# A change to a kernel

A Trainium2 kernel in raw Bass. Each change is traced through the code before it is run; then its result is given, and at the end why.

## The kernel

This version passes the check below. Parts that the changes do not touch are left out, as marked.

~~~python
from contextlib import ExitStack
import concourse.bass as bass
from concourse import mybir
ALU = mybir.AluOpType
ACT = mybir.ActivationFunctionType
F32 = mybir.dt.float32
F32R = mybir.dt.float32r
I32 = mybir.dt.int32
AX_X = mybir.AxisListType.X
P = 128
B = 16
D = 256
# ... lines 13 to 20 left out
GROUPS = B // 2
GT = 2 * P
# ... lines 23 to 26 left out
SELF, CROSS, FF, L1 = "self", "cross", "ff", "l1"
KIND = [SELF, CROSS, FF, L1, CROSS, SELF, CROSS, FF]
LAST = len(KIND) - 1
L1PH = KIND.index(L1)
# ... lines 31 to 46 left out
HIDDEN_BIAS = {2: "L0_xattn_ff_bp", 7: "L3_xattn_bp"}
Q_SCALE = [HD ** -0.5, HD ** -0.5, None, None, 1.0, HD ** -0.5, HD ** -0.5, None]
V_SCALE = [1.0, 1.0, None, None, HD ** -0.5, 1.0, 1.0, None]
UNITS = 4
# ... lines 51 to 59 stand in the diff
    return ph <= LAST and KIND[ph] in (SELF, CROSS)
LOOP = 2
def later(ph, g, left, n):
    return (ph, g + n) if left >= n else (ph + 1, n - left - 1)
def projected(ph, g, left):
    after = later(ph, g, left, 1)
    return after if attends(ph) and attends(after[0]) else None
def prepared(ph, g, left):
    if attends(ph):
        after = later(ph, g, left, 2)
        return after if attends(after[0]) or left == 1 else None
    if KIND[ph] == L1:
        return (ph, g + 2) if left >= 2 else None if left else (ph + 1, 0)
# ... lines 73 to 88 stand in the diff
    if KIND[ph] == L1:
# ... lines 90 to 99 stand in the diff
for _p in range(LAST + 1):
    G_BASE.append(_n + opening_uses(_p))
    _n = G_BASE[-1] + (GROUPS - 2) * body_uses(_p, LOOP) + body_uses(_p, 1) + body_uses(_p, 0)
G_BASE.append(_n)
assert all(n % 2 == 0 for n in G_BASE)
def uses_before(ph, g):
    if isinstance(g, int) and g == GROUPS - 1:
        return G_BASE[ph] + (GROUPS - 2) * body_uses(ph, LOOP) + body_uses(ph, 1)
    return G_BASE[ph] + g * body_uses(ph, LOOP)
def halves_before(ph, g):
    if isinstance(g, int):
        return uses_before(ph, g) // 2
    return G_BASE[ph] // 2 + g * (body_uses(ph, LOOP) // 2)
def quads_before(ph, g):
    return GROUPS * before(QUADS, ph) + g * QUADS[ph]
def quads_behind(ph, g):
    return quads_before(ph, g) + QUADS[ph]
def o_before(ph, g):
# ... lines 118 to 123 stand in the diff
    return 2 * norms_before(ph, 0 if KIND[ph] == L1 else g)
def build(nc, t, out):
    with ExitStack() as ctx:
        def sb(name, shape, dt=F32):
            return ctx.enter_context(nc.sbuf_tensor(name, shape, dt))
        def sem(name):
            return ctx.enter_context(nc.semaphore(name))
        X = sb("X", [P, B, D])
        XB = sb("XB", [P, 2, D])
        WAh, WAl = sb("WAh", [P, 6 * CH], F32R), sb("WAl", [P, 6 * CH], F32R)
        WBh, WBl = sb("WBh", [P, 2 * CH], F32R), sb("WBl", [P, 2 * CH], F32R)
        raw = sb("raw", [P, 8 * CH])
        big = sb("big", [P, 8 * CH])
        Oh, Ol = sb("Oh", [P, 2 * CH], F32R), sb("Ol", [P, 2 * CH], F32R)
# ... lines 138 to 143 stand in the diff
        PT = sb("PT", [P, 2, 4 * P])
        ident = sb("ident", [P, P])
        bo_rows = sb("bo_rows", [P, 9, D])
        norm_cols = sb("norm_cols", [P, len(NORMS), 2, 2])
# ... lines 148 to 159 left out
        GE, Uf = Pr[:, :, 0:GT], Pr[:, :, GT:2 * GT]
        TT = big[:, 8 * GT:20 * GT].rearrange("p (m n) -> p m n", m=12)
        cA = big[:, 20 * GT:21 * GT]
        cB = big[:, 21 * GT:23 * GT].rearrange("p (b e n) -> p b e n", b=2, e=2)
        cU = big[:, 0:2 * GT].rearrange("p (b n) -> p b n", b=2)
        R1, R2, R3 = sb("R1", [P, 2, D]), sb("R2", [P, 2, D]), sb("R3", [P, 2, D])
        mask_row = big[0:1, 24 * GT:24 * GT + B * P].bitcast(I32)
        mask_tile = WBh[:, 12 * P:12 * P + GT]
# ... lines 168 to 185 left out
        params_loaded = sem("params_loaded")
        first_loaded = [sem(f"first_loaded_{w}") for w in "qkvo"]
        raw_loaded = sem("raw_loaded")
        big_loaded = sem("big_loaded")
# ... lines 190 to 195 stand in the diff
        second_split = sem("second_split")
        cb_zeroed = sem("cb_zeroed")
        wa_rounded, wa_split = sem("wa_rounded"), sem("wa_split")
        wb_rounded, wb_split = sem("wb_rounded"), sem("wb_split")
        g_full = sem("g_full")
        m_full, merged = sem("m_full"), sem("merged")
        g_drained = [sem("g_drained0"), sem("g_drained1")]
# ... lines 203 to 206 left out
        cu_copied = sem("cu_copied")
# ... lines 208 to 232 left out
        def rows_of(ph):
            w = [t[n] for n in WEIGHTS[ph]]
            if KIND[ph] == FF:
# ... lines 236 to 238 left out
            if KIND[ph] == L1:
# ... lines 240 to 245 left out
            for n in (1, 2):
                to = raw[:, 2 * n * CH:(2 * n + 2) * CH].rearrange("p (c n) -> p c n", c=2)
                if KIND[ph] == SELF:
# ... lines 249 to 254 left out
        RAW_DMAS = [{SELF: 4, CROSS: 8, FF: 2, L1: 4}[k] for k in KIND]
# ... lines 256 to 261 left out
        def stacked(ph, c):
            return KIND[ph] == CROSS and c in (3, 5)
        PARAMS = 2
        def gh_due(ph, g, tiles):
            return GROUPS * 8 * sum(k == FF for k in KIND[:ph]) + 8 * g + tiles
        def o_parts(O, o):
            return O[:, :].rearrange("p (b n) -> p b n", b=2)[:, :, o * GT:(o + 1) * GT]
        def product_parts(W, n):
# ... lines 270 to 274 left out
                return [(to[:, :, h * P:(h + 1) * P], of[:, :, 0:P]),
                        (to[:, :, CH + h * DB:CH + (h + 1) * DB], of[:, :, P:DC])]
            at = 2 * NA + H1 * D + (h // 2) * D
            parts = [(W[:, 2 * NA + h * D:2 * NA + (h + 1) * D], ps[:, 0:D])]
# ... lines 279 to 284 stand in the diff
        def opens(g):
            return isinstance(g, int) and g == 0
        def opened(count):
            return not (isinstance(count, int) and count == 0)
        def groups(eng, body, ph, first=True):
            if first:
                body(ph, 0, LOOP)
            with eng.Fori(1, GROUPS - 2) as g:
                body(ph, g, LOOP)
            body(ph, GROUPS - 2, 1)
            body(ph, GROUPS - 1, 0)
        @block.sync
        def _(sp):
            def load_weights(ph):
                for to, src in rows_of(ph):
                    sp.dma_start(to, src).then_inc(raw_loaded, 16)
            def load_context(ph, g):
                n = context_preps_before(ph, g)
                src = t["ctx_768"][bass.ds(2 * g, 2), :, :].rearrange("b p n -> p b n")
                if ph == L1PH and not opens(g):
# ... lines 305 to 320 stand in the diff
                                 X[:, bass.ds(2 * g, 2), :]).then_inc(stored, 16)
            xs = t["x"].rearrange("b p n -> p b n")
            sp.dma_start(X[:, 0:2, :], xs[:, 0:2, :]).then_inc(x_loaded, 16)
            for n, ((to, src), loaded) in enumerate(zip(rows_of(0), first_loaded)):
                sp.dma_start(to, src).then_inc(loaded, 16)
                if n == 1:
                    sp.dma_start(X[:, 2:4, :], xs[:, 2:4, :]).then_inc(x_second_loaded, 16)
# ... lines 328 to 334 stand in the diff
                    if KIND[ph] != L1:
                        sp.wait_ge(wa_split, wa_due(ph, A_CHUNKS[ph]))
                        sp.wait_ge(wb_split, wb_due(ph, B_CHUNKS[ph]))
                    load_weights(ph + 1)
                if ph + 1 == L1PH:
                    sp.wait_ge(m_full, merges_before(ph, 0))
                    sp.dma_start(raw_v1[:, 0, :], t["L1_xattn_Wv"][0:P, :]).then_inc(big_loaded, 16)
                    sp.dma_start(raw_v1[0:DB, 1, :], t["L1_xattn_Wv"][P:DC, :]).then_inc(big_loaded, 16)
                    sp.dma_start(raw_v1[DB:P, 1, :], t["L1_xattn_Wv"][P:DC, :]).then_inc(big_loaded, 16)
                    sp.dma_start(raw_o1, t["L1_xattn_Wo"].rearrange("(c p) n -> p c n", p=P)).then_inc(big_loaded, 16)
                if ph == L1PH:
                    load_context(ph, 0)
                    sp.wait_ge(pre_turned, H1)
                    load_weights(ph + 1)
                    sp.wait_ge(pre_full, 2 * H1)
                    sp.dma_start(mask_row, t["mask_BxS2_if1"].rearrange("b n -> (b n)").unsqueeze(0)).then_inc(mask_loaded, 16)
                groups(sp, body, ph, not attends(ph))
            sp.wait_ge(stored, 16 * GROUPS)
        @block.gpsimd
        def _(pool):
# ... lines 355 to 368 left out
            def body(ph, g, left):
# ... lines 370 to 372 left out
                if KIND[ph] != L1:
                    if opened(merges_before(ph, g)):
                        pool.wait_ge(merged, merges_before(ph, g))
                    if ph == L1PH + 1:
                        pool.wait_ge(post_done, B if left == 0 else B - 2)
                    pool.tensor_tensor(XB[:, :, :], X[:, bass.ds(2 * g, 2), :],
                                       bo_rows[:, ph:ph + 1, :].to_broadcast([P, 2, D]), ALU.add).then_inc(xb_ready, 1)
                if KIND[ph] == FF:
                    for m in range(8):
                        pool.wait_ge(gh_done, gh_due(ph, g, m + 1))
                        pool.tensor_tensor(Ol[:, m * GT:(m + 1) * GT], Uf[:, m % 4, :],
                                           Oh[:, m * GT:(m + 1) * GT].bitcast(F32), ALU.subtract).then_inc(gl_done, 1)
# ... lines 385 to 396 left out
        def _(act):
# ... lines 398 to 407 left out
            def turn_x_batch(ph, b, use, k):
                act.wait_ge(g_full, use + 1)
                x_part(ph, b, psG[k])
            def x_part(ph, b, ps):
                if KIND[ph] == L1:
                    act.activation(hTh[:, :, b * P:(b + 1) * P], ps[:, 0:GT].rearrange("p (c n) -> p c n", c=2),
                                   ACT.Copy).then_inc(x_turned, 1)
                    return
                for c in range(2):
# ... lines 417 to 436 stand in the diff
                for h in range(4):
                    ins = act.activation(Pr[:, i % 4, h * P:(h + 1) * P], scores[:, h * P:(h + 1) * P], ACT.Exp,
                                         bias=negmax[:, i % 4, h:h + 1], accum_out=esum[:, i % 4, h:h + 1])
                ins.then_inc(exp_done, 1)
# ... lines 441 to 444 left out
            def drain_q(ph, u, use, k=0):
                act.wait_ge(g_full, use + 1)
                act.activation(Q[:, 2 * u:2 * u + 2, :], psG[k][:, :].rearrange("p (f n) -> p f n", f=2),
                               ACT.Copy, scale=Q_SCALE[ph]).then_inc(g_drained[k], 1)
# ... lines 449 to 451 left out
            def drain_k(u, use):
                act.wait_ge(g_full, use + 1)
                act.activation(K[:, 2 * u:2 * u + 2, :], psG[1][:, :].rearrange("p (f n) -> p f n", f=2),
                               ACT.Copy).then_inc(g_drained[1], 1)
            def drain_v(ph, half, use):
                act.wait_ge(g_full, use + 1)
                act.activation(V[:, 1, half * 512:(half + 1) * 512], psG[1][:, :], ACT.Copy,
                               scale=V_SCALE[ph]).then_inc(g_drained[1], 1)
            def project(ph, use):
                for u in range(4):
# ... lines 462 to 464 left out
                    if ph and u != 1:
                        act.wait_ge(g_full, G_BASE[ph] - opening_uses(ph))
# ... lines 467 to 469 left out
                if KIND[ph] == CROSS:
                    turn_second(ph)
                drain_k(3, use + 7)
                for i in range(3):
                    exps(ph, 0, i, psS[i])
# ... lines 475 to 481 stand in the diff
                    drain_v(ph, 1, use + 11)
            def attention(ph, g, left):
                ub, proj, nxt = uses_before(ph, g), projected(ph, g, left), prepared(ph, g, left)
                p0 = 12 if proj else 0
                for u in range(2):
                    if proj and opens(g):
# ... lines 488 to 495 left out
                    elif proj and left == 0:
# ... lines 497 to 504 left out
                    elif proj:
# ... lines 506 to 521 left out
                if left == 1:
                    act.wait_ge(raw_loaded, raw_due(ph + 1))
                    act.wait_ge(g_full, ub + 8)
# ... lines 525 to 532 left out
                if proj:
                    exps(*proj, 0, psS[0])
                    exps(*proj, 1, psS[1])
                    drain_v(proj[0], 1, ub + 11)
# ... lines 537 to 544 stand in the diff
                nxt, ub = prepared(ph, g, left), uses_before(ph, g)
                bias = hid_cols[:, list(HIDDEN_BIAS).index(ph), :]
                if opens(g):
                    act.wait_ge(params_loaded, 16 * PARAMS)
                def gate(m):
# ... lines 550 to 552 left out
                    act.activation(GE[:, m % 4, :], hidden_ps[m % 4][:, GT:2 * GT], ACT.Gelu,
                                   bias=bias[:, 8 + m:9 + m]).then_inc(gelu_done, 1)
                def round_hidden(m):
                    act.wait_ge(hidden_done, gh_due(ph, g, m + 1))
                    act.activation(Oh[:, m * GT:(m + 1) * GT], Uf[:, m % 4, :], ACT.Copy).then_inc(gh_done, 1)
                if opens(g):
# ... lines 559 to 570 left out
            def reassociated(ph, g, left):
                nxt, ub, qb = prepared(ph, g, left), uses_before(ph, g), quads_before(ph, g)
                at = l1_order(left).index
                def round_u(i):
# ... lines 575 to 578 left out
                    act.activation(U[:, CH + j * GT:CH + (j + 1) * GT], psO[1][:, 0:GT], ACT.Copy).then_inc(o_rounded, 1)
# ... lines 580 to 597 left out
                if left == 0:
                    for c in range(3):
                        round_chunk(ph + 1, c)
                    turn_x_batch(nxt[0], 0, ub + at("X0"), 1)
                if left:
# ... lines 603 to 611 stand in the diff
                if left:
# ... lines 613 to 619 stand in the diff
            def drain_t(u, use, k):
                act.wait_ge(g_full, use + 1)
                act.activation(TT[:, 2 * u:2 * u + 2, :], psG[k][:, :].rearrange("p (m n) -> p m n", m=2),
                               ACT.Copy, scale=D1 ** -0.5).then_inc(g_drained[k], 1)
# ... lines 624 to 628 left out
            bodies = {SELF: attention, CROSS: attention, FF: mlp, L1: reassociated}
# ... lines 630 to 635 left out
            for ph in range(len(KIND)):
                if KIND[ph] == L1:
# ... lines 638 to 643 left out
                                act.wait_ge(pre_full, n - 1)
                            act.activation(Pr[:, 2 * s, :], psS[s][:, :], ACT.Copy).then_inc(pre_q, 1)
                        if n >= 1:
                            round_product(n - 1)
# ... lines 648 to 654 stand in the diff
                    exps(ph, 0, 0, l1_ps[0])
                if attends(ph) and opening_uses(ph):
                    project(ph, G_BASE[ph] - context_uses(ph) - 12)
                groups(act, bodies[KIND[ph]], ph)
        @block.vector
        def _(dve):
            def moments_part(step, done, st, m, y, a, c, e, n):
# ... lines 662 to 666 left out
                elif n == 1:
# ... lines 668 to 671 left out
                elif n == 2:
                    dve.wait_ge(step, done + 6)
                    dve.tensor_tensor(e, c[:, 0, :], c[:, 1, :], ALU.add).then_inc(step, 1)
                elif n == 3:
                    dve.wait_ge(step, done + 7)
                    dve.tensor_scalar(a[:, 0, :].bitcast(I32), e.bitcast(I32), 1, None, ALU.logical_shift_right).then_inc(step, 1)
                elif n == 4:
                    dve.wait_ge(step, done + 8)
                    dve.tensor_scalar(y[:, 0, :].bitcast(I32), a[:, 0, :].bitcast(I32), -1.0, MAGIC, ALU.mult, ALU.add).then_inc(step, 1)
                else:
# ... lines 682 to 685 left out
                    elif at == 1:
# ... lines 687 to 690 left out
            def norm_part(ph, g, n):
                done = LN_STEPS * norms_before(ph, g)
                if KIND[ph] == L1:
                    if n == 0:
                        for b in range(2):
                            dve.tensor_copy(Z[:, b:b + 1, :], X[:, bass.ds(2 * g + b, 1), :]).then_inc(z_ready, 1)
                elif n == 0:
                    for b in range(2):
                        dve.bn_stats(stats[:, b, :], X[:, bass.ds(2 * g + b, 1), :].rearrange("p b n -> p (b n)")).then_inc(ln_step, 1)
                elif n < NORM_PARTS - 1:
                    moments_part(ln_step, done + 2, stats, means[:, :], rstd, sa, sc, ve[:, :], n - 1)
                else:
                    dve.wait_ge(ln_step, done + LN_STEPS)
                    for b in range(2):
                        dve.tensor_scalar(Z[:, b:b + 1, :], X[:, bass.ds(2 * g + b, 1), :], means[:, b:b + 1], rstd[:, 3, b:b + 1],
# ... lines 706 to 709 left out
            def turn_x_batch(ph, g, b, use, k):
                dve.wait_ge(g_full, use + 1)
                x_low(ph, g, b, psG[k]).then_inc(g_drained[k], 1)
# ... lines 713 to 715 left out
            def x_low(ph, g, b, ps):
                r, done = 2 * (GROUPS * ph + g), 4 * norms_before(ph, g)
                cols = slice(b * P, (b + 1) * P)
                dve.wait_ge(x_turned, r + b + 1)
                if KIND[ph] == L1:
                    return dve.tensor_tensor(hTl[:, :, cols], ps[:, 0:GT].rearrange("p (c n) -> p c n", c=2),
# ... lines 722 to 728 left out
            def turn_c_batch(ph, g, b, use, k):
                ps, cols = psG[k], slice(b * P, (b + 1) * P)
                dve.wait_ge(g_full, use + 1)
                dve.wait_ge(c_turned, 2 * context_preps_before(ph, g) + b + 1)
                if KIND[ph] == L1:
                    dve.tensor_copy(cB[0:DB, b, 0, :], ps[0:DB, P:2 * P])
                    dve.tensor_copy(cB[DB:P, b, 1, :], ps[DB:P, P:2 * P]).then_inc(g_drained[k], 1)
                else:
                    dve.tensor_tensor(cTl[:, :, cols], ps[:, 0:GT].rearrange("p (c n) -> p c n", c=2),
                                      cTh[:, :, cols].bitcast(F32), ALU.subtract).then_inc(g_drained[k], 1)
            def turn_x(ph, g, first):
                for b in range(2):
                    turn_x_batch(ph, g, b, first[0] + b, (first[1] + b) % 2)
            def turn_c(ph, g, first):
                for b in range(2):
                    turn_c_batch(ph, g, b, first[0] + b, (first[1] + b) % 2)
            def copy_context(g):
                if not opens(g):
                    dve.wait_ge(pv_done, quads_before(L1PH, g))
                dve.tensor_copy(cU[:, :, 0:DC], cRaw[:, :, 0:DC]).then_inc(cu_copied, 1)
            def maxima(ph, g, i, scores):
                dve.reduce_max(negmax[:, i % 4, :], scores, AX_X, negate=True).then_inc(max_ready, 1)
            def score_maxima(ph, g, i):
                dve.wait_ge(s_full, quads_before(ph, g) + i + 1)
                ps = l1_ps[i % 3] if KIND[ph] == L1 else psS[i % 4]
# ... lines 754 to 764 left out
            def residual(ph, g, b, sums=psO):
                dve.wait_ge(m_full, merges_before(ph, g) + b + 1)
                dve.wait_ge(xb_ready, norms_before(ph, g) + 1)
                dve.tensor_tensor(X[:, bass.ds(2 * g + b, 1), :], sums[b][:, 0:D].unsqueeze(1), XB[:, b:b + 1, :],
                                  ALU.add).then_inc(merged, 1)
            def own_writes(ph, g):
                if opened(merges_before(ph, g)):
                    dve.wait_ge(merged, merges_before(ph, g))
                if ph == L1PH + 1:
                    dve.wait_ge(post_done, B - 2 if opens(g) else B)
            def drain_k(u, use, k=1):
                dve.wait_ge(g_full, use + 1)
                dve.tensor_copy(K[:, 2 * u:2 * u + 2, :], psG[k][:, :].rearrange("p (f n) -> p f n", f=2)).then_inc(g_drained[k], 1)
            def drain_q(ph, u, use):
                dve.wait_ge(g_full, use + 1)
                dve.tensor_scalar(Q[:, 2 * u:2 * u + 2, :], psG[0][:, :].rearrange("p (f n) -> p f n", f=2), Q_SCALE[ph], None,
                                  ALU.mult).then_inc(g_drained[0], 1)
            def drain_v(ph, half, use, b=0):
                dve.wait_ge(g_full, use + 1)
                dve.tensor_scalar(V[:, b, half * 512:(half + 1) * 512], psG[b][:, :], V_SCALE[ph], None,
                                  ALU.mult).then_inc(g_drained[b], 1)
            def project(ph, use):
# ... lines 787 to 808 left out
                if KIND[ph] == CROSS:
                    turn_second(ph, 0)
                    drain_v(ph, 0, use + 9, 1)
                    reciprocals(ph, 0, 1)
                    turn_second(ph, 1)
# ... lines 814 to 820 stand in the diff
                    drain_v(ph, 1, use + 10)
                    reciprocals(ph, 0, 2)
                    reciprocals(ph, 0, 3)
                    turn_second(ph, 0)
                    turn_second(ph, 1)
            def attention(ph, g, left):
                ub, proj, nxt = uses_before(ph, g), projected(ph, g, left), prepared(ph, g, left)
                p0 = 12 if proj else 0
# ... lines 829 to 841 left out
                if ph == L1PH + 1 and opens(g):
                    for n in range(POST_PARTS):
                        post_part(GROUPS - 1, n)
# ... lines 845 to 849 left out
                if proj:
# ... lines 851 to 862 left out
                    if opens(g):
# ... lines 864 to 868 left out
                    if opens(g):
# ... lines 870 to 890 left out
                for use, k in zip(order, ring_places(order)):
# ... lines 892 to 894 left out
                    else:
                        turn = turn_x_batch if use[0] == "X" else turn_c_batch
                        turn(*nxt, b, ub + p0 + k, k % 2)
                    if use in ("X0", "X1") and proj:
                        for i in range(2):
                            reciprocals(*proj, 2 * b + i)
                    if use == "M0" and left == 1:
                        dve.wait_ge(wa_split, wa_due(ph + 1, 2))
                        low_chunk(ph + 1, 2)
                    if use == "M1" and left == 1:
                        low_chunk(ph + 1, 3)
            def mlp(ph, g, left):
                nxt, ub = prepared(ph, g, left), uses_before(ph, g)
                bias = hid_cols[:, list(HIDDEN_BIAS).index(ph), :]
                if opens(g):
                    dve.wait_ge(params_loaded, 16 * PARAMS)
                own_writes(ph, g)
                if opens(g):
                    low_b(ph, 0)
                    low_b(ph, 1)
                for m in range(8):
# ... lines 916 to 918 left out
                    dve.scalar_tensor_tensor(Uf[:, m % 4, :], hidden_ps[m % 4][:, 0:GT], bias[:, m:m + 1], GE[:, m % 4, :],
# ... lines 920 to 927 left out
            def reassociated(ph, g, left):
                nxt, ub, qb = prepared(ph, g, left), uses_before(ph, g), quads_before(ph, g)
                at = l1_order(left).index
                own_writes(ph, g)
                def low_u(i):
# ... lines 933 to 936 left out
                    cols = slice(CH + j * GT, CH + (j + 1) * GT)
                    dve.wait_ge(o_rounded, o_before(ph, g) + i + 1)
                    dve.tensor_tensor(lo[:, cols], psO[1][:, 0:GT], hi[:, cols].bitcast(F32),
                                      ALU.subtract).then_inc(o_drained, 1)
                def add_stream(b):
                    use = at(f"M{b}")
                    k = use % 2
                    if not opens(g):
                        dve.wait_ge(post_done, 2 * g)
                    dve.wait_ge(g_full, ub + use + 1)
                    dve.tensor_tensor(R1[:, b:b + 1, :], psG[k][:, 0:D].unsqueeze(1), X[:, bass.ds(2 * g + b, 1), :],
                                      ALU.add).then_inc(g_drained[k], 1)
                    dve.wait_ge(g_drained[k], halves_before(ph, g) + use // 2 + 1)
# ... lines 950 to 954 left out
                def last_norm(start, end):
                    for n in range(start, end):
                        if not opens(g):
# ... lines 958 to 985 left out
                if left:
                    low_u(3)
                    turn_c_batch(ph, g + 1, 0, ub + at("C0"), 1)
                else:
                    turn_x_batch(*nxt, 0, ub + at("X0"), 1)
                    low_u(3)
                    turn_x_batch(*nxt, 1, ub + at("X1"), 0)
                    low_chunk(ph + 1, 2)
                add_stream(1)
                if left:
# ... lines 996 to 1003 stand in the diff
            def post_part(g, n):
                done = POST_STEPS * g + 2
                if n < 14:
                    moments_part(post_step, done, pstats, pmeans[:, :], prstd, psa, psc, pve[:, :], n)
# ... lines 1008 to 1011 left out
                for b in range(2):
# ... lines 1013 to 1015 left out
                    elif n == 15:
                        dve.wait_ge(post_step, done + 1 + b)
                        dve.tensor_tensor(R3[:, b, :], R2[:, b, :], bo_rows[:, L1PH, :], ALU.mult).then_inc(post_step, 1)
                    else:
                        dve.wait_ge(post_step, done + 3 + b)
                        dve.tensor_tensor(X[:, bass.ds(2 * g + b, 1), :], R3[:, b:b + 1, :], bo_rows[:, 8:9, :],
                                          ALU.add).then_inc(post_done, 1)
            def write_mask(g):
                dve.tensor_scalar(mask_added, mask_row[:, bass.ds(g * GT, GT)], 0, NEG, ALU.is_equal,
# ... lines 1025 to 1043 left out
            bodies = {SELF: attention, CROSS: attention, FF: mlp, L1: reassociated}
# ... lines 1045 to 1052 left out
            for ph in range(len(KIND)):
                if KIND[ph] == L1:
# ... lines 1055 to 1073 left out
                    turn_c(ph, 0, (G_BASE[ph] - 8, 0))
# ... lines 1075 to 1078 left out
                    turn_x(ph, 1, (G_BASE[ph] - 2, 0))
                    score_maxima(ph, 0, 0)
                if attends(ph) and opening_uses(ph):
                    project(ph, G_BASE[ph] - context_uses(ph) - 12)
# ... lines 1083 to 1086 left out
        def _(pe):
# ... lines 1088 to 1091 left out
            def bank_free(ph, g, k):
                pe.wait_ge(g_drained[k % 2], halves_before(ph, g) + k // 2)
            def turn_x_batch(ph, g, b, k, free):
                free(k)
                pe.wait_ge(z_ready, 2 * (GROUPS * ph + g) + b + 1)
                for c in range(2):
                    ins = pe.transpose(psG[k % 2][:, c * P:(c + 1) * P], Z[:, b, c * P:(c + 1) * P], ident[:, :])
                ins.then_inc(g_full, 1)
            def turn_c_batch(ph, g, b, k, free):
                if b == 0:
                    pe.wait_ge(context_loaded, 32 * (context_preps_before(ph, g) + 1))
                free(k)
                for c in range(2):
                    ins = pe.transpose(psG[k % 2][:, c * P:(c + 1) * P], cRaw[:, b, c * P:(c + 1) * P], ident[:, :])
                ins.then_inc(g_full, 1)
            def turn_second(ph):
                for b in range(2):
                    pe.wait_ge(z_ready, 2 * (GROUPS * ph + 1) + b + 1)
# ... lines 1110 to 1112 left out
            def turn_x(ph, g, first, free):
                for b in range(2):
                    turn_x_batch(ph, g, b, first + b, free)
            def turn_c(ph, g, first, free):
                for b in range(2):
                    turn_c_batch(ph, g, b, first + b, free)
            def turn_probabilities(ph, g, i):
                qb = quads_before(ph, g)
                ps = psS[0 if KIND[ph] == L1 else i % 4]
                pe.wait_ge(p_ready, qb + i + 1)
                if KIND[ph] == L1 and i >= 1:
# ... lines 1124 to 1127 left out
            def project(ph, u, k, free, keys):
                context = KIND[ph] == CROSS and keys
                c0 = 2 * keys
                pe.wait_ge(wa_split, wa_due(ph, c0 + 2))
                free(k)
                for f in (2 * u, 2 * u + 1):
                    ps = psG[k % 2][:, (f % 2) * GT:(f % 2 + 1) * GT]
                    for c in range(2):
                        cols = slice((c0 + c) * CH + f * P, (c0 + c) * CH + (f + 1) * P)
                        if context and c == 1:
                            pe.matmul(ps, WAh[:, cols], cTh[:, 1, :], start=False, stop=False)
                            ins = pe.matmul(ps, WAh[:, cols], cTl[:, 1, :], start=False, stop=True)
                        else:
                            h, l = (cTh, cTl) if context else (hTh, hTl)
                            ins = three(ps, WAh[:, cols], WAl[:, cols], h[:, c, :], l[:, c, :], c == 0, c == 1)
                ins.then_inc(g_full, 1)
            def values(ph, b, half, k, free):
                cross = KIND[ph] == CROSS
                ps, tok = psG[k % 2][:, :], slice(b * P, (b + 1) * P)
                pe.wait_ge(wa_split, wa_due(ph, 6))
                free(k)
                h, l = (cTh, cTl) if cross else (hTh, hTl)
# ... lines 1150 to 1156 left out
                ins.then_inc(g_full, 1)
            def scores(ph, g, s):
                if ph or s or not opens(g):
# ... lines 1160 to 1171 left out
            def attention(ph, g, left):
                proj, nxt = projected(ph, g, left), prepared(ph, g, left)
                hb, qb, ob = halves_before(ph, g), quads_before(ph, g), o_before(ph, g)
                p0 = 12 if proj else 0
# ... lines 1176 to 1181 stand in the diff
                        values(proj[0], k % 2, (k - 8) // 2, k, free)
                def weigh(j):
                    pe.wait_ge(pt_ready, qb + 2 * j + 2)
                    if j < 2:
                        pe.wait_ge(g_drained[j], hb)
                        pe.wait_ge(g_drained[1 - j], hb)
# ... lines 1188 to 1238 left out
                turn_probabilities(ph, g, 0)
                turn_probabilities(ph, g, 1)
                if ph == 0 and opens(g):
                    turn_probabilities(ph, g, 2)
# ... lines 1243 to 1249 stand in the diff
                piece(1)
                if not (ph == 0 and opens(g)):
                    turn_probabilities(ph, g, 3)
                piece(2)
# ... lines 1254 to 1268 left out
                for use, k in zip(order, ring_places(order)):
                    if use[0] == "M":
                        merge(int(use[1]))
                    else:
                        turn = turn_x_batch if use[0] == "X" else turn_c_batch
                        turn(*nxt, int(use[1]), p0 + k, free)
            def mlp(ph, g, left):
                nxt, hb = prepared(ph, g, left), halves_before(ph, g)
                def free(k):
                    bank_free(ph, g, k)
                for k in (0, 1):
                    pe.wait_ge(g_drained[k], hb)
                pe.wait_ge(wa_split, wa_due(ph, 4))
                for m in range(8):
                    if m >= 4:
                        pe.wait_ge(hidden_done, gh_due(ph, g, m - 3))
                    for part in range(2):
                        for c in range(2):
                            at = (2 * c + part) * CH + m * P
                            ins = three(hidden_ps[m % 4][:, part * GT:(part + 1) * GT], WAh[:, at:at + P], WAl[:, at:at + P],
# ... lines 1289 to 1291 left out
                if nxt:
                    turn_x(*nxt, 0, free)
                pe.wait_ge(wb_split, wb_due(ph, B_CHUNKS[ph]))
                for b in range(2):
                    for m in range(8):
                        if b == 0:
                            pe.wait_ge(gl_done, gh_due(ph, g, m + 1))
                        o, w = slice(m * GT + b * P, m * GT + (b + 1) * P), slice(m * D, (m + 1) * D)
                        ins = three(psO[b][:, 0:D], Oh[:, o], Ol[:, o], WBh[:, w], WBl[:, w], m == 0, m == 7)
                    ins.then_inc(m_full, 1)
            def context_scores(g, i):
# ... lines 1303 to 1307 left out
                if i == 3:
                    pe.wait_ge(exp_done, quads_before(L1PH, g) + 1)
# ... lines 1310 to 1312 left out
                for p in range(2):
                    pe.matmul(ps[:, p * GT:(p + 1) * GT], TT[:, H1 + 2 * j + p, tok],
# ... lines 1315 to 1320 left out
            def reassociated(ph, g, left):
                nxt, hb = prepared(ph, g, left), halves_before(ph, g)
                qb, ob = quads_before(ph, g), o_before(ph, g)
                at = l1_order(left).index
                def free(k):
                    bank_free(ph, g, k)
                def weigh(i):
                    b = i // 2
                    pe.wait_ge(pt_ready, qb + i + 1)
                    if i == 0:
                        pe.wait_ge(cu_copied, g + 1)
# ... lines 1332 to 1335 left out
                    for e in range(2):
                        ins = pe.matmul(psO[1][e * DB:(e + 1) * DB, 0:GT], cU[:, b, P:DC], pairs[:, :, e, :],
                                        start=True, stop=True)
                    ins.then_inc(pv_done, 1)
                def merge(b):
                    k = at(f"M{b}")
                    free(k)
# ... lines 1343 to 1346 left out
                    ins.then_inc(g_full, 1)
                def next_tiles(u):
                    if left:
                        stream_by_a(u, at(f"T{u}"), free)
                if left:
                    pe.wait_ge(g_drained[1], hb - 1)
                else:
                    for k in (0, 1):
                        pe.wait_ge(g_drained[k], hb)
# ... lines 1356 to 1358 left out
                if left:
                    pe.wait_ge(g_drained[1], hb)
# ... lines 1361 to 1370 left out
                if left == 0:
                    turn_x_batch(*nxt, 0, at("X0"), free)
                next_tiles(3)
                weigh(3)
                if left:
                    turn_c_batch(ph, g + 1, 0, at("C0"), free)
                else:
                    turn_x_batch(*nxt, 1, at("X1"), free)
                next_tiles(4)
# ... lines 1380 to 1387 stand in the diff
                if left >= 2:
                    turn_x(*nxt, at("X0"), free)
            def stream_by_a(u, k, free):
                free(k)
                for m in (2 * u, 2 * u + 1):
                    for c in range(2):
                        at = c * NA + m * P
                        ins = three(psG[k % 2][:, (m % 2) * GT:(m % 2 + 1) * GT], WAh[:, at:at + P], WAl[:, at:at + P],
                                    hTh[:, c, :], hTl[:, c, :], c == 0, c == 1)
                ins.then_inc(g_full, 1)
            def products_of_weights():
                def turn(n):
                    h, s = n % H1, n % 2
                    if 2 <= n < H1:
                        pe.wait_ge(pre_q, n - 1)
                    if n >= 2:
                        pe.wait_ge(pre_k, n - 1)
                    if n == H1:
                        pe.wait_ge(big_loaded, 64)
                    for d in range(2):
                        at = h * D1 + d * P
                        if n < H1:
                            for c in range(2):
                                pe.transpose(psS[s][:, d * D + c * P:d * D + (c + 1) * P], raw_q1[:, c, at:at + P], ident[:, :])
                        w = raw_k1 if n < H1 else raw_v1
                        for c in range(2):
                            ins = pe.transpose(psO[s][:, (2 * d + c) * P:(2 * d + c + 1) * P], w[:, c, at:at + P], ident[:, :])
                    ins.then_inc(pre_turned, 1)
# ... lines 1416 to 1438 left out
                pe.wait_ge(raw_loaded, raw_due(L1PH))
                turn(0)
                for n in range(2 * H1):
                    if n + 1 < 2 * H1:
                        turn(n + 1)
                    product(n)
            bodies = {SELF: attention, CROSS: attention, FF: mlp, L1: reassociated}
            pe.wait_ge(ident_ready, 2)
            turn_x(0, 0, 0, lambda k: None)
            for ph in range(len(KIND)):
                if KIND[ph] == L1:
                    first = (G_BASE[ph] - opening_uses(ph)) // 2
                    for k in (0, 1):
                        pe.wait_ge(g_drained[k], first)
                    pe.wait_ge(merged, merges_before(ph, 0))
                    products_of_weights()
                    def free(k):
                        pe.wait_ge(g_drained[k % 2], first + k // 2)
                    for u in range(2):
                        pe.wait_ge(pre_lo, 2 * H1 - 1 + u)
                        stream_by_a(u, u, free)
                    turn_c(ph, 0, 2, free)
                    for u in range(2, 6):
                        stream_by_a(u, 2 + u, free)
                    turn_x(ph, 1, 8, free)
# ... lines 1464 to 1466 left out
                if attends(ph) and opening_uses(ph):
                    first = (G_BASE[ph] - context_uses(ph) - 12) // 2
                    def free(k):
                        pe.wait_ge(g_drained[k % 2], first + k // 2)
# ... lines 1471 to 1476 stand in the diff
                    scores(ph, 0, 0)
                    if KIND[ph] == CROSS:
                        turn_second(ph)
# ... lines 1480 to 1488 stand in the diff
    import numpy as np
    import concourse.bacc as bacc
    from concourse.bass_utils import run_bass_kernel_spmd
    laid_out = {name: inputs[name] for name in ["x", "ctx_768", "mask_BxS2_if1"] + [n for ws in WEIGHTS for n in ws]}
# ... lines 1493 to 1497 left out
    rows = BIASES[:L1PH] + ["L1_xattn_gamma"] + BIASES[L1PH + 1:] + ["L1_xattn_beta"]
# ... lines 1499 to 1501 left out
    for name, a in laid_out.items():
        arrays[f"in_{name}"] = a = np.ascontiguousarray(a)
        tensors[name] = nc.dram_tensor(f"in_{name}", a.shape, mybir.dt.from_np(a.dtype), kind="ExternalInput").ap()
    out = nc.dram_tensor("out_x", (B, P, D), F32, kind="ExternalOutput").ap()
# ... lines 1506 to 1508 left out
~~~

## The check

Each version is built for the chip and then run in the instruction-level simulator with its race detector on. The run must end, and the outputs must be finite and agree with the reference within bounds. A version can fail by a data race, a semaphore race, a deadlock, NaN or inf, wrong values, a read of memory that it has not written, or a refusal by the build. The simulator fills memory that was never written with NaN and refuses most reads of bytes that still belong to an earlier tile.

## Change 1, to the kernel above

~~~diff
--- before.py
+++ after.py
@@ -51,9 +51,13 @@
 PAIR = 2
 QUADS = [{SELF: 8, CROSS: 8, FF: 0, L1: 4}[k] for k in KIND]
 O_USES = [{SELF: 4, CROSS: 4, FF: 0, L1: 4}[k] for k in KIND]
-PREP_USES = {SELF: 2, CROSS: 4, FF: 2, L1: 2}
+PREP_USES = [4 if k == CROSS and CROSS not in KIND[:n] else 2 for n, k in enumerate(KIND)]
 A_CHUNKS = [{SELF: 6, CROSS: 6, FF: 4, L1: 0}[k] for k in KIND]
 B_CHUNKS = [{SELF: 2, CROSS: 2, FF: 2, L1: 0}[k] for k in KIND]
+def turned(ph):
+    return KIND[ph] == CROSS and CROSS not in KIND[:ph]
+def reloaded(ph):
+    return KIND[ph] == CROSS and not turned(ph)
 def before(counts, ph):
     return sum(counts[:ph])
 def attends(ph):
@@ -73,16 +77,16 @@
     after = later(ph, g, left, 1)
     return None if after[0] == LAST + 1 else after
 def prep_uses(group):
-    return PREP_USES[KIND[group[0]]] if group else 0
+    return PREP_USES[group[0]] if group else 0
 def l1_order(left):
     if left == 0:
-        return ["M0", "X0", "X1", "M1", "C0", "C1"]
+        return ["M0", "X0", "X1", "M1"]
     order = ["T0", "T1", "T2", "M0", "T3", "C0", "T4", "M1", "C1", "T5"]
     return order + ["X0", "X1"] if left >= 2 else order
 def tail_order(nxt):
     if not nxt:
         return ["M0", "M1"]
-    return ["X0", "M0", "X1", "C0", "M1", "C1"] if KIND[nxt[0]] == CROSS else ["X0", "M0", "X1", "M1"]
+    return ["X0", "M0", "X1", "C0", "M1", "C1"] if turned(nxt[0]) else ["X0", "M0", "X1", "M1"]
 def ring_places(order):
     return [sum(u[0] != "M" for u in order[:n]) for n in range(len(order))]
 def body_uses(ph, left):
@@ -90,10 +94,10 @@
         return len(l1_order(left))
     return 12 * bool(projected(ph, 0, left)) + prep_uses(prepared(ph, 0, left))
 def context_uses(ph):
-    return 2 * (KIND[ph] == CROSS)
+    return 2 * turned(ph)
 def opening_uses(ph):
     if attends(ph) and not (ph and attends(ph - 1)):
-        return 12 + context_uses(ph) + (PREP_USES[KIND[ph]] if ph == 0 else 0)
+        return 12 + context_uses(ph) + (PREP_USES[ph] if ph == 0 else 0)
     return 10 if KIND[ph] == L1 else 0
 G_BASE = []
 _n = 0
@@ -118,6 +122,8 @@
     return GROUPS * before(O_USES, ph) + g * O_USES[ph]
 def context_preps_before(ph, g):
     return GROUPS * sum(k in (CROSS, L1) for k in KIND[:ph]) + g
+def reloads_before(ph, g):
+    return GROUPS * sum(reloaded(p) for p in range(ph)) + g
 def norms_before(ph, g):
     return GROUPS * sum(k != L1 for k in KIND[:ph]) + g
 def merges_before(ph, g):
@@ -138,6 +144,8 @@
         hTh, hTl = sb("hTh", [P, 2, GT], F32R), sb("hTl", [P, 2, GT], F32R)
         hTf = sb("hTf", [P, 2, GT])
         cRaw = sb("cRaw", [P, 2, 2 * P])
+        with nc.sbuf_tensor("cBack", [P, 4, GT], F32) as cBack:
+            pass
         cTh, cTl = sb("cTh", [P, 2, GT], F32R), sb("cTl", [P, 2, GT], F32R)
         Z = sb("Z", [P, 2, D])
         Pr = sb("Pr", [P, 4, 4 * P])
@@ -190,6 +198,7 @@
         context_loaded = sem("context_loaded")
         mask_loaded = sem("mask_loaded")
         stored = sem("stored")
+        context_kept, context_back = sem("context_kept"), sem("context_back")
         ident_ready = sem("ident_ready")
         sign_ready = sem("sign_ready")
         second_full = sem("second_full")
@@ -279,6 +288,8 @@
             return parts + [(W[:, at:at + D], ps[:, D:2 * D])] if e else parts
         def key_tile(n):
             return Pr[:, 2 * (n % 2) + 1, :] if n < H1 else Pr[:, n % 4, :]
+        kept_hi = nc.dram_tensor("kept_hi", (GROUPS, P, 2, GT), F32, kind="Internal").ap()
+        kept_lo = nc.dram_tensor("kept_lo", (GROUPS, P, 2, GT), F32, kind="Internal").ap()
         block = ctx.enter_context(nc.Block())
         def chunk(c):
             return slice(c * CH, (c + 1) * CH)
@@ -305,16 +316,27 @@
                     sp.wait_ge(cu_copied, g)
                 elif ph > 1 or not opens(g):
                     sp.wait_ge(c_turned, 2 * n)
-                if ph == L1PH + 1 and opens(g):
-                    sp.wait_ge(cu_copied, GROUPS)
                 sp.dma_start(cRaw[:, :, 0:DC], src).then_inc(context_loaded, 16)
                 sp.dma_start(cRaw[:, :, DC:2 * P], src[:, :, P:DC]).then_inc(context_loaded, 16)
+            def keep_context(g):
+                sp.dma_start(kept_hi[bass.ds(g, 1), :, :, :].rearrange("g p c n -> p (g c) n"), cBack[:, 0:2, :]).then_inc(context_kept, 16)
+                sp.dma_start(kept_lo[bass.ds(g, 1), :, :, :].rearrange("g p c n -> p (g c) n"), cBack[:, 2:4, :]).then_inc(context_kept, 16)
+            def fetch_context(g):
+                sp.wait_ge(context_kept, 32 * GROUPS)
+                sp.dma_start(cBack[:, 0:2, :], kept_hi[bass.ds(g, 1), :, :, :].rearrange("g p c n -> p (g c) n")).then_inc(context_back, 16)
+                sp.dma_start(cBack[:, 2:4, :], kept_lo[bass.ds(g, 1), :, :, :].rearrange("g p c n -> p (g c) n")).then_inc(context_back, 16)
             def body(ph, g, left):
                 nxt = prepared(ph, g, left)
                 if KIND[ph] == L1 and left:
                     load_context(ph, g + 1)
-                elif nxt and KIND[nxt[0]] == CROSS:
+                elif nxt and turned(nxt[0]):
                     load_context(*nxt)
+                    for k in (0, 1):
+                        sp.wait_ge(g_drained[k], halves_before(ph, g) + body_uses(ph, left) // 2)
+                    keep_context(nxt[1])
+                elif nxt and reloaded(nxt[0]):
+                    sp.wait_ge(g_full, uses_before(ph, g) + 12 * bool(projected(ph, g, left)))
+                    fetch_context(nxt[1])
                 if ph == LAST:
                     sp.wait_ge(merged, merges_before(ph, g) + 2)
                     sp.dma_start(out[bass.ds(2 * g, 2), :, :].rearrange("b p n -> p b n"),
@@ -328,7 +350,8 @@
             sp.dma_start(X[:, 4:B, :], xs[:, 4:B, :]).then_inc(x_rest_loaded, 16)
             for ph in range(len(KIND)):
                 if attends(ph) and ph and not attends(ph - 1):
-                    load_context(ph, 1)
+                    sp.wait_ge(g_full, G_BASE[ph])
+                    fetch_context(1)
                 if attends(ph):
                     body(ph, 0, LOOP)
                 if ph < LAST and ph + 1 != L1PH + 1:
@@ -417,20 +440,22 @@
                     ins = act.activation(hTh[:, c, b * P:(b + 1) * P], ps[:, c * P:(c + 1) * P], ACT.Identity,
                                          scale=norm_cols[:, ph, 0, c:c + 1], bias=norm_cols[:, ph, 1, c:c + 1])
                 ins.then_inc(x_turned, 1)
-            def turn_c_batch(ph, b, use, k):
+            def turn_c_batch(ph, g, b, use, k):
                 ps = psG[k]
                 act.wait_ge(g_full, use + 1)
                 if KIND[ph] == L1:
                     act.activation(cA[:, b * P:(b + 1) * P], ps[:, 0:P], ACT.Copy).then_inc(c_turned, 1)
                 else:
+                    if not opens(g):
+                        act.wait_ge(context_kept, 32 * g)
                     act.activation(cTh[:, :, b * P:(b + 1) * P], ps[:, 0:GT].rearrange("p (c n) -> p c n", c=2),
                                    ACT.Copy).then_inc(c_turned, 1)
             def turn_x(ph, g, first):
                 for b in range(2):
                     turn_x_batch(ph, b, first[0] + b, (first[1] + b) % 2)
-            def turn_c(ph, first):
+            def turn_c(ph, g, first):
                 for b in range(2):
-                    turn_c_batch(ph, b, first[0] + b, (first[1] + b) % 2)
+                    turn_c_batch(ph, g, b, first[0] + b, (first[1] + b) % 2)
             def exps(ph, g, i, scores):
                 qb = quads_before(ph, g)
                 act.wait_ge(max_ready, qb + i + 1)
@@ -475,7 +500,6 @@
                 if KIND[ph] == CROSS:
                     drain_v(ph, 1, use + 11)
                     exps(ph, 0, 3, psS[3])
-                    turn_c(ph, (use + 12, 0))
                 else:
                     exps(ph, 0, 3, psS[3])
                     turn_second(ph)
@@ -537,8 +561,10 @@
                 order = tail_order(nxt)
                 for use, k in zip(order, ring_places(order)):
                     if use[0] in "XC":
-                        turn = turn_x_batch if use[0] == "X" else turn_c_batch
-                        turn(nxt[0], int(use[1]), ub + p0 + k, k % 2)
+                        if use[0] == "X":
+                            turn_x_batch(nxt[0], int(use[1]), ub + p0 + k, k % 2)
+                        else:
+                            turn_c_batch(*nxt, int(use[1]), ub + p0 + k, k % 2)
                     if use in ("X0", "X1") and proj:
                         exps(*proj, 2 + int(use[1]), psS[2 + int(use[1])])
             def mlp(ph, g, left):
@@ -603,9 +629,9 @@
                     drain_t(3, ub + at("T3"), 0)
                 round_u(3)
                 if left:
-                    turn_c_batch(ph, 0, ub + at("C0"), 1)
+                    turn_c_batch(ph, g + 1, 0, ub + at("C0"), 1)
                     drain_t(4, ub + at("T4"), 0)
-                    turn_c_batch(ph, 1, ub + at("C1"), 0)
+                    turn_c_batch(ph, g + 1, 1, ub + at("C1"), 0)
                     drain_t(5, ub + at("T5"), 1)
                 if left >= 2:
                     turn_x(*nxt, (ub + at("X0"), 0))
@@ -613,7 +639,6 @@
                     exps(ph, g + 1, 0, l1_ps[0])
                 if left == 0:
                     turn_x_batch(nxt[0], 1, ub + at("X1"), 0)
-                    turn_c(nxt[0], (ub + at("C0"), 0))
             def drain_turned(ph, g, i):
                 act.wait_ge(t_full, quads_before(ph, g) + i + 1)
                 act.activation(PT[:, i % 2, :], psS[0][:, :], ACT.Copy).then_inc(pt_ready, 1)
@@ -648,7 +673,7 @@
                     round_product(2 * H1 - 1)
                     for u in range(2):
                         drain_t(u, G_BASE[ph] - 10 + u, u)
-                    turn_c(ph, (G_BASE[ph] - 8, 0))
+                    turn_c(ph, 0, (G_BASE[ph] - 8, 0))
                     for u in range(2, 6):
                         drain_t(u, G_BASE[ph] - 8 + u, u % 2)
                     turn_x(ph, 1, (G_BASE[ph] - 2, 0))
@@ -814,7 +839,6 @@
                     drain_v(ph, 1, use + 10)
                     reciprocals(ph, 0, 2)
                     reciprocals(ph, 0, 3)
-                    turn_c(ph, 1, (use + 12, 0))
                 else:
                     drain_v(ph, 0, use + 9, 1)
                     reciprocals(ph, 0, 1)
@@ -996,8 +1020,6 @@
                     turn_c_batch(ph, g + 1, 1, ub + at("C1"), 0)
                     copy_context(g + 1)
                     score_maxima(ph, g + 1, 0)
-                else:
-                    turn_c(*nxt, (ub + at("C0"), 0))
                 if left >= 2:
                     turn_x(*nxt, (ub + at("X0"), 0))
             POST_PARTS = 17
@@ -1176,6 +1198,8 @@
                 def free(k):
                     bank_free(ph, g, k)
                 def piece(k):
+                    if k == 1 and reloaded(proj[0]):
+                        pe.wait_ge(context_back, 32 * (reloads_before(*proj) + 1))
                     if proj and k < 8:
                         project(proj[0], k // 2, k, free, k % 2 == 1)
                     elif proj:
@@ -1243,7 +1267,7 @@
                     turn_probabilities(ph, g, 3)
                 if opens(g) and opening_uses(ph):
                     pe.wait_ge(second_split, 2 * (ph > 0) + 2)
-                pe.wait_ge(g_drained[1], hb - (KIND[proj[0]] == CROSS))
+                pe.wait_ge(g_drained[1], hb - turned(proj[0]))
                 piece(0)
                 if not (ph == 0 and opens(g)):
                     turn_probabilities(ph, g, 2)
@@ -1380,8 +1404,6 @@
                 merge(1)
                 if left:
                     turn_c_batch(ph, g + 1, 1, at("C1"), free)
-                else:
-                    turn_c(*nxt, at("C0"), free)
                 if left:
                     context_scores(g + 1, 0)
                 next_tiles(5)
@@ -1471,6 +1493,8 @@
                     if ph == 0:
                         free(1)
                     for k in range(7):
+                        if k == 4 and reloaded(ph):
+                            pe.wait_ge(context_back, 32 * (reloads_before(ph, 0) + 1))
                         project(ph, k % 4, k, free, k >= 4)
                     for k in range(2):
                         pe.wait_ge(g_drained[k], first + 3)
@@ -1480,9 +1504,7 @@
                     project(ph, 3, 7, free, True)
                     for k in range(8, 12):
                         values(ph, k % 2, (k - 8) // 2, k, free)
-                    if KIND[ph] == CROSS:
-                        turn_c(ph, 1, 12, free)
-                    else:
+                    if KIND[ph] != CROSS:
                         turn_second(ph)
                 groups(pe, bodies[KIND[ph]], ph)
 def kernel(**inputs):
~~~

### Trace

1. The hunks, in order.
 - Tables: `PREP_USES` becomes per phase, [2,4,2,2,2,2,2,2]. `turned` holds for phase 1 only, `reloaded` for phases 4 and 6. `l1_order(0)`, `tail_order`, `context_uses`, `opening_uses` and `reloads_before` follow.
 - `cBack`: [P,4,GT] F32, allocated and released just before `cTh`, `cTl`.
 - New semaphores `context_kept`, `context_back`; DRAM `kept_hi`, `kept_lo`.
 - SP: `keep_context`, `fetch_context`, new waits; the `cu_copied` wait for phase 4 is dropped.
 - ACT: `turn_c_batch` takes g and waits on `context_kept`; the phase-4 context turns go.
 - DVE and PE: the same turns go; PE waits on `context_back`; the `g_drained[1]` offset uses `turned`.

2. Is `cBack` the memory of `cTh` and `cTl`? It takes 4*256*4 = 4096 B per partition, and `cTh` and `cTl` take 2048 B each. The `with` exits before they are allocated, so a stack allocator gives them that range: `cBack[:, 0:2]` is `cTh`, `cBack[:, 2:4]` is `cTl`. Net SBUF growth is zero. Both sides of each DMA are F32, so no cast is needed on the SP queue. The Trainium skill says casts are tied to GpSimd, which this avoids. The bytes are already rounded values and return unchanged.

3. Do the ring counts remain even and agreed? An L1 body with left 0 has M0, X0, X1, M1 = 4 uses; left 1 has 10, left 2 has 12. Phase 4 opening is 12. Attention bodies preparing phase 4 or 6 use 12+2 = 14; those preparing phase 1 use 16. All are even. In `reassociated`, X0 is at use 1 (bank 1), X1 at use 2 (bank 0), M1 at use 3 (bank 1), matching the printed bank arguments. ACT, DVE and PE all lose C0 and C1 there, and all three lose the opening turns. Counts agree.

4. Are the contexts kept after they are complete? Body (0,6) prepares (1,0), body (0,7) prepares (1,1), and phase 1 bodies 0 to 5 prepare groups 2 to 7: eight keeps. SP waits for `halves_before(ph, g) + body_uses(ph, left) // 2` on both banks, at (0,6) the previous halves plus 8. C0 and C1 end on different banks, and each DVE subtraction that writes `cTl` increments its bank's `g_drained`. That instruction first waited `c_turned`, so ACT's `cTh` write is covered too. The DMA reads finished bytes.

5. Can the next group overwrite bytes still being saved? ACT for group g runs `act.wait_ge(context_kept, 32 * g)` before its `cTh` write. For g=1 that is 32, both DMAs of group 0; for g=7 it is 224. DVE's `cTl` write follows ACT through `c_turned`. A new keep is issued only after that group drained, hence after the earlier threshold was met. No later DMA can therefore fill an earlier count.

6. Could SP's added drain wait stall something it must supply? In body (1,0) SP issues the context load for group 2 before waiting for the body to drain. Phase 2 weights come after that wait, but ACT consumes none of them before left 1. In body (0,7), keep(0) has already been issued before load(1,1). No circular wait appears.

7. The raw context loads: phase 1 makes 8, L1 makes 8 starting from n=8, and no later phase loads. The first L1 load waits `c_turned` 16, so `cRaw` is free. PE's thresholds `32 * (context_preps_before(ph, g) + 1)` count the same loads. The dropped `cu_copied` wait guarded a load that no longer exists.

8. Phase 4 fetches: body (3,7) waits `g_full` at its start and `context_kept` 256, then fetches group 0; `context_back` reaches 32. The last earlier readers of `cTh` were phase 1 projections, long before. PE waits 32 at k=4, the first opening projection with keys. SP then waits `g_full` at `G_BASE[4]`, after all twelve opening uses including values, and fetches group 1 to 64. Body (4,0) waits 64 at `piece(1)`. SP waits `uses_before(4,0)+12` before fetching group 2 to 96. PE in body (4,1) waits 96. For the last projection, body (4,6) waits 256, supplied from body (4,5).

9. Phase 6: body (5,6) fetches group 0 to 288, and body (5,7) waits 32*(8+1) = 288. SP in (5,7) waits out the twelve uses before fetching group 1. The last fetch is issued in (6,5). Each fetch follows PE's wait on the preceding one, so `context_back` has no ambiguous increments. DRAM reads follow the full completion count of the writes, the ordering the Trainium skill asks for between dependent DMAs.

10. Does PE read `hTl` too early? For a reloaded target, X1 is the last use on bank 1 and the printed wait becomes `hb`; `free(0)` covers X0. For phase 1, C1 is last on bank 1, so `hb - 1` still covers X1, and `free(1)` covers C1 before the first key piece. In the phase 4 opening, `free(0)` waits for X1, which follows X0 on DVE's in-order queue. In body (4,0), `hb` on bank 1 equals the drain of use 11, the count that the old `hb - 1` gave with C1 present.

11. Does `reloaded(proj[0])` meet `proj` None? The printed main path already indexes `proj[0]` before `piece(0)`. Whether an omitted path calls `piece(1)` without a projection is in lines left out.

12. The DMA views use `"g p c n -> p (g c) n"` with g of size 1. The merge has only one outer element, so the addressed elements are well defined: partition stride 512 elements, 128 partitions, 2 rows of 256. Shapes equal `cBack[:, 0:2, :]`. Whether the builder merges a size-one axis with a non-matching stride is unprinted. Context data is the same `ctx_768` for every cross phase and is copied without a phase norm, so reuse preserves values.

13. The forecast is a pass. The riskiest access is the fetch into `cTh`/`cTl` under the name `cBack`; it is closed by `sp.wait_ge(g_full, uses_before(ph, g) + 12 * bool(projected(ph, g, left)))` on the write side and PE's `context_back` wait on the read side. The residue is build acceptance of the released handle and the merged view.

Verdict before the run: it passes the check (chance of passing: 75 in 100).

### Result

The version read memory that it had not written, or went out of bounds.

~~~text
RuntimeError: Attempt to read data for sbuf tensor cBack (id: 20) accessed memory that's potentially conflicting with
  - cTh (line 134, 
~~~

## Trying a fix

The message, cut after `(line 134, `, refuses a read named `cBack` (id 20) because its bytes may conflict with `cTh`. Line 134 of the changed file is the `return` in `sb`, which every tile passes through. `cBack` is 4*256*4 = 4096 B per partition, but its `with` closes before `cTh` and `cTl`, 2048 B each, take that range. ACT and DVE write those names; `keep_context` then reads the released `cBack`. The `with nc.sbuf_tensor("cBack", ...)` line set this off, and no wait cures it. `fetch_context` has the same slip as a write. A repair must name the live tiles on both sides. Keeps can bitcast their source to F32 on SP. Fetches should produce float32r for the matmuls; the Trainium skill's DMA page makes that a cast, allowed only from GpSimd, so fetches move there.

~~~diff
--- before.py
+++ after.py
@@ -145,6 +145,4 @@
         hTf = sb("hTf", [P, 2, GT])
         cRaw = sb("cRaw", [P, 2, 2 * P])
-        with nc.sbuf_tensor("cBack", [P, 4, GT], F32) as cBack:
-            pass
         cTh, cTl = sb("cTh", [P, 2, GT], F32R), sb("cTl", [P, 2, GT], F32R)
         Z = sb("Z", [P, 2, D])
@@ -291,4 +289,8 @@
         kept_hi = nc.dram_tensor("kept_hi", (GROUPS, P, 2, GT), F32, kind="Internal").ap()
         kept_lo = nc.dram_tensor("kept_lo", (GROUPS, P, 2, GT), F32, kind="Internal").ap()
+        def fetch_context(eng, g):
+            eng.wait_ge(context_kept, 32 * GROUPS)
+            eng.dma_start(cTh[:, :, :], kept_hi[bass.ds(g, 1), :, :, :].rearrange("g p c n -> p (g c) n")).then_inc(context_back, 16)
+            eng.dma_start(cTl[:, :, :], kept_lo[bass.ds(g, 1), :, :, :].rearrange("g p c n -> p (g c) n")).then_inc(context_back, 16)
         block = ctx.enter_context(nc.Block())
         def chunk(c):
@@ -320,10 +322,6 @@
                 sp.dma_start(cRaw[:, :, DC:2 * P], src[:, :, P:DC]).then_inc(context_loaded, 16)
             def keep_context(g):
-                sp.dma_start(kept_hi[bass.ds(g, 1), :, :, :].rearrange("g p c n -> p (g c) n"), cBack[:, 0:2, :]).then_inc(context_kept, 16)
-                sp.dma_start(kept_lo[bass.ds(g, 1), :, :, :].rearrange("g p c n -> p (g c) n"), cBack[:, 2:4, :]).then_inc(context_kept, 16)
-            def fetch_context(g):
-                sp.wait_ge(context_kept, 32 * GROUPS)
-                sp.dma_start(cBack[:, 0:2, :], kept_hi[bass.ds(g, 1), :, :, :].rearrange("g p c n -> p (g c) n")).then_inc(context_back, 16)
-                sp.dma_start(cBack[:, 2:4, :], kept_lo[bass.ds(g, 1), :, :, :].rearrange("g p c n -> p (g c) n")).then_inc(context_back, 16)
+                sp.dma_start(kept_hi[bass.ds(g, 1), :, :, :].rearrange("g p c n -> p (g c) n"), cTh[:, :, :].bitcast(F32)).then_inc(context_kept, 16)
+                sp.dma_start(kept_lo[bass.ds(g, 1), :, :, :].rearrange("g p c n -> p (g c) n"), cTl[:, :, :].bitcast(F32)).then_inc(context_kept, 16)
             def body(ph, g, left):
                 nxt = prepared(ph, g, left)
@@ -335,7 +333,4 @@
                         sp.wait_ge(g_drained[k], halves_before(ph, g) + body_uses(ph, left) // 2)
                     keep_context(nxt[1])
-                elif nxt and reloaded(nxt[0]):
-                    sp.wait_ge(g_full, uses_before(ph, g) + 12 * bool(projected(ph, g, left)))
-                    fetch_context(nxt[1])
                 if ph == LAST:
                     sp.wait_ge(merged, merges_before(ph, g) + 2)
@@ -350,7 +345,4 @@
             sp.dma_start(X[:, 4:B, :], xs[:, 4:B, :]).then_inc(x_rest_loaded, 16)
             for ph in range(len(KIND)):
-                if attends(ph) and ph and not attends(ph - 1):
-                    sp.wait_ge(g_full, G_BASE[ph])
-                    fetch_context(1)
                 if attends(ph):
                     body(ph, 0, LOOP)
@@ -401,4 +393,13 @@
                     pool.tensor_tensor(XB[:, :, :], X[:, bass.ds(2 * g, 2), :],
                                        bo_rows[:, ph:ph + 1, :].to_broadcast([P, 2, D]), ALU.add).then_inc(xb_ready, 1)
+                    ahead = prepared(ph, g, left)
+                    if opens(g) and reloaded(ph) and opening_uses(ph):
+                        pool.wait_ge(g_full, G_BASE[ph] - opening_uses(ph))
+                        fetch_context(pool, 0)
+                        pool.wait_ge(g_full, G_BASE[ph])
+                        fetch_context(pool, 1)
+                    if ahead and reloaded(ahead[0]):
+                        pool.wait_ge(g_full, uses_before(ph, g) + 12 * bool(projected(ph, g, left)))
+                        fetch_context(pool, ahead[1])
                 if KIND[ph] == FF:
                     for m in range(8):
~~~

Every access now names `cTh` or `cTl`, so the ownership conflict is gone and no space is added. The fetch order and the totals 32, 64, up to 512 stay; each fetch still follows the reading matmuls through `g_full` and PE's preceding `context_back` wait. New risks are a cycle through left-out Pool work, since Pool now waits on `g_full`, and acceptance of the F32 to F32R cast. The first read hid all later events, which keeps the forecast moderate. Chance of passing: 66 in 100.

The patched version deadlocked.

~~~text
DeadlockException: Deadlock detected!
simulate(): machine quiescent with 23 timeline(s) still parked — deadlock:
  core 0 I-13310: parked on SemWait { wait: SyncWait { sync_type: semaphore, id: 115, ant_name: Some("context_back"), wait_mode: sem_ge_imm, wait_value: Some(32), wait_reg: None }, receive_overhead_ns: 12 }
  core 0 I-195: parked on SemWait { wait: SyncWait { sync_type: semaphore, id: 122, ant_name: Some("wa_split"), wait_mode: sem_ge_imm, wait_value: Some(22), wait_reg: None }, receive_overhead_ns: 0 }
  core 0 I-2491: parked on SemWait { wait: SyncWait { sync_type: semaphore, id: 125, ant_name: Some("g_full"), wait_mode: sem_ge_imm, wait_value: Some(358), wait_reg: None }, receive_overhead_ns: 8 }
  core 0 I-2493: parked on DeviceAcquire { device: Engine { engine: Activation, component: WAIT_STAGE }, role: OTHER, parts: DeviceParts { mask: 65535, mode: 0 } }
[cut]
~~~

### A second try, on top of the first

The first try cured its fault: the `cBack` conflict is gone. Its patch fell short. PE waits for `context_back` 32; `g_full` 358 is `G_BASE[4]` = 364 less 12, plus 6, so the parked drain needs opening use 5 while PE stops before use 4. `wa_split` 22 = 6+6+4+6 is phase 4's sum. Group 0's fetch never completed. The message is cut before any Pool line; the move to GpSimd likely stalled in, or was skipped by, left-out Pool control. A repair needs an issuer with printed order and a rounded F32R producer. SP can fetch into live F32 `cRaw`, idle after `cu_copied` reaches 8, and ACT can copy into `cTh`, then `cTl`. One 2048 B tile serves both halves if SP waits for each copy; PE waits for both.

~~~diff
--- before.py
+++ after.py
@@ -198,4 +198,5 @@
         stored = sem("stored")
         context_kept, context_back = sem("context_kept"), sem("context_back")
+        context_rounded = sem("context_rounded")
         ident_ready = sem("ident_ready")
         sign_ready = sem("sign_ready")
@@ -289,8 +290,12 @@
         kept_hi = nc.dram_tensor("kept_hi", (GROUPS, P, 2, GT), F32, kind="Internal").ap()
         kept_lo = nc.dram_tensor("kept_lo", (GROUPS, P, 2, GT), F32, kind="Internal").ap()
-        def fetch_context(eng, g):
+        def fetch_context(eng, ph, g):
+            n = reloads_before(ph, g)
             eng.wait_ge(context_kept, 32 * GROUPS)
-            eng.dma_start(cTh[:, :, :], kept_hi[bass.ds(g, 1), :, :, :].rearrange("g p c n -> p (g c) n")).then_inc(context_back, 16)
-            eng.dma_start(cTl[:, :, :], kept_lo[bass.ds(g, 1), :, :, :].rearrange("g p c n -> p (g c) n")).then_inc(context_back, 16)
+            eng.wait_ge(cu_copied, GROUPS)
+            for part, kept in enumerate((kept_hi, kept_lo)):
+                if opened(n) or part:
+                    eng.wait_ge(context_rounded, 2 * n + part)
+                eng.dma_start(cRaw[:, :, :], kept[bass.ds(g, 1), :, :, :].rearrange("g p c n -> p (g c) n")).then_inc(context_back, 16)
         block = ctx.enter_context(nc.Block())
         def chunk(c):
@@ -333,4 +338,6 @@
                         sp.wait_ge(g_drained[k], halves_before(ph, g) + body_uses(ph, left) // 2)
                     keep_context(nxt[1])
+                elif nxt and reloaded(nxt[0]):
+                    fetch_context(sp, *nxt)
                 if ph == LAST:
                     sp.wait_ge(merged, merges_before(ph, g) + 2)
@@ -345,4 +352,6 @@
             sp.dma_start(X[:, 4:B, :], xs[:, 4:B, :]).then_inc(x_rest_loaded, 16)
             for ph in range(len(KIND)):
+                if attends(ph) and ph and not attends(ph - 1):
+                    fetch_context(sp, ph, 1)
                 if attends(ph):
                     body(ph, 0, LOOP)
@@ -393,13 +402,4 @@
                     pool.tensor_tensor(XB[:, :, :], X[:, bass.ds(2 * g, 2), :],
                                        bo_rows[:, ph:ph + 1, :].to_broadcast([P, 2, D]), ALU.add).then_inc(xb_ready, 1)
-                    ahead = prepared(ph, g, left)
-                    if opens(g) and reloaded(ph) and opening_uses(ph):
-                        pool.wait_ge(g_full, G_BASE[ph] - opening_uses(ph))
-                        fetch_context(pool, 0)
-                        pool.wait_ge(g_full, G_BASE[ph])
-                        fetch_context(pool, 1)
-                    if ahead and reloaded(ahead[0]):
-                        pool.wait_ge(g_full, uses_before(ph, g) + 12 * bool(projected(ph, g, left)))
-                        fetch_context(pool, ahead[1])
                 if KIND[ph] == FF:
                     for m in range(8):
@@ -458,4 +458,9 @@
                 for b in range(2):
                     turn_c_batch(ph, g, b, first[0] + b, (first[1] + b) % 2)
+            def round_context(ph, g):
+                n = reloads_before(ph, g)
+                for part, to in enumerate((cTh, cTl)):
+                    act.wait_ge(context_back, 32 * n + 16 * (part + 1))
+                    act.activation(to[:, :, :], cRaw[:, :, :], ACT.Copy).then_inc(context_rounded, 1)
             def exps(ph, g, i, scores):
                 qb = quads_before(ph, g)
@@ -502,4 +507,5 @@
                     drain_v(ph, 1, use + 11)
                     exps(ph, 0, 3, psS[3])
+                    round_context(ph, 1)
                 else:
                     exps(ph, 0, 3, psS[3])
@@ -569,4 +575,6 @@
                     if use in ("X0", "X1") and proj:
                         exps(*proj, 2 + int(use[1]), psS[2 + int(use[1])])
+                if nxt and reloaded(nxt[0]):
+                    round_context(*nxt)
             def mlp(ph, g, left):
                 nxt, ub = prepared(ph, g, left), uses_before(ph, g)
@@ -641,4 +649,5 @@
                 if left == 0:
                     turn_x_batch(nxt[0], 1, ub + at("X1"), 0)
+                    round_context(*nxt)
             def drain_turned(ph, g, i):
                 act.wait_ge(t_full, quads_before(ph, g) + i + 1)
@@ -1201,5 +1210,5 @@
                 def piece(k):
                     if k == 1 and reloaded(proj[0]):
-                        pe.wait_ge(context_back, 32 * (reloads_before(*proj) + 1))
+                        pe.wait_ge(context_rounded, 2 * (reloads_before(*proj) + 1))
                     if proj and k < 8:
                         project(proj[0], k // 2, k, free, k % 2 == 1)
@@ -1496,5 +1505,5 @@
                     for k in range(7):
                         if k == 4 and reloaded(ph):
-                            pe.wait_ge(context_back, 32 * (reloads_before(ph, 0) + 1))
+                            pe.wait_ge(context_rounded, 2 * (reloads_before(ph, 0) + 1))
                         project(ph, k % 4, k, free, k >= 4)
                     for k in range(2):
~~~

SP needs only the completed keeps, `cu_copied` and ACT's preceding copy. ACT copies after its last wait on `g_full` in the opening or the body tail, past the twelve projection uses, so PE has finished with the old context. Both counts advance alternately: 16 and 1, then 32 and 2. No SBUF is added, and copying rounded values keeps them. ACT now stalls for DMAs, and a cycle or another access of `cRaw` in left-out lines is the remaining risk. Chance of passing: 73 in 100.

The patched version passed the check.

The passing run confirms that the stored context survives the round trip; no part was run alone, nor on a chip. The claim "every tile passes through" `sb` is false: `cBack` came straight from `nc.sbuf_tensor`. That a repair needs "a rounded F32R producer" is shown by no message; the keeps show only that an F32 view can be read on SP. The Pool explanation was guesswork about left-out lines. The patch adds order: the lo fetch now waits for ACT's hi copy. For the keeps it changes only the name: the same bytes go to the same place, and the check is quiet.

## Why change 1 failed

The deciding rule is printed with the check: most reads are refused where the bytes belong to another tile. Its words are "an earlier tile"; the message applies it to a tile allocated later. Before the change every printed access to these bytes used the owning names, `cTh` and `cTl`. The first try's deadlock is a separate fault: `context_back` never reached 32, and no printed line shows why.

On a chip, not run, an engine or DMA sees only addresses, and the traced waits order the accesses, so likely only the checker objects.

The trace in hindsight. Step 2 went wrong. It computed the overlap correctly, then closed on sizes, dtypes and "The bytes are already rounded values and return unchanged." It assumed that equal addresses make a legal read and never held the alias against the stated rule of the check. Three printed facts sufficed: the `with` ends in `pass`, `cTh, cTl` are allocated on the following line, and `keep_context` reads `cBack` although every earlier write of that data names `cTh` or `cTl`.

Step 13 named the fetch the riskiest access but closed it with `g_full` and `context_back` waits. Those order accesses; they do not change which tensor owns the bytes. The keep's read comes earlier. The step also left the released handle as a question for the build, while the refusal came at a data read.

The counts in steps 4, 8 and 9 hold on recount: eight keeps reach 256, the phase 4 fetches take `context_back` from 32 to 256, and phase 6 starts at 288. Step 12's open question about the merged view is answered by the patched version, which keeps that `rearrange`.

To carry over. When a change reaches live bytes through a handle whose allocation has already been released, check which tile owns those bytes now and whether the checker permits the read; semaphore ordering does not settle that.
